# A change to a kernel

A Trainium2 kernel in raw Bass. Each change is traced through the code before it is run; then its result is given, and at the end why.

## The inputs

From the reference program:

~~~python
kernel_name = 'mk_cond_resid_d1_seqx_r2_6301cc'
_drawn_inputs = setup_inputs
def setup_inputs(seed: int=0):
    np.random.seed(seed)
    _w = jnp.asarray
    def _rec_inputs():
        import jax
        import jax.numpy as jnp
        _rk = jax.random.key(seed)
        x = -0.0002928 + 1 * jax.random.normal(jax.random.fold_in(_rk, 1), (8, 512, 512), jnp.float32)
        _lenS = 512 - jax.random.randint(jax.random.fold_in(_rk, 7), (8,), 0, max(1, 512 // 4) + 1, jnp.int32)
        _lenS2 = 512 - jax.random.randint(jax.random.fold_in(_rk, 8), (8,), 0, max(1, 512 // 4) + 1, jnp.int32)
        cond_1024 = 0.0061147 + 1.02565 * jax.random.normal(jax.random.fold_in(_rk, 11), (8, 512), jnp.float32)
        return (x, cond_1024)
    x, cond_1024 = _rec_inputs()
    def _L0_cond_setup():
        import jax, jax.numpy as jnp
        import numpy as np
        D_MODEL = 512
        NUM_HEADS = 16
        HEAD_DIM = D_MODEL // NUM_HEADS
        def _split_heads(t):
            B, S, _ = t.shape
            return t.reshape(B, S, NUM_HEADS, HEAD_DIM).transpose(0, 2, 1, 3)
        key = jax.random.key(seed)
        ks = jax.random.split(key, 8)
        B, S = (4, 512)
        scale = 1.0 / np.sqrt(D_MODEL)
        return {'x': jax.random.normal(ks[0], (B, S, D_MODEL), jnp.float32), 'tokens': jax.random.normal(ks[1], (B, 1, D_MODEL), jnp.float32), 'Wq': jax.random.normal(ks[2], (D_MODEL, D_MODEL), jnp.float32) * scale, 'bq': jnp.zeros((D_MODEL,), jnp.float32), 'Wk': jax.random.normal(ks[3], (D_MODEL, D_MODEL), jnp.float32) * scale, 'bk': jnp.zeros((D_MODEL,), jnp.float32), 'Wv': jax.random.normal(ks[4], (D_MODEL, D_MODEL), jnp.float32) * scale, 'bv': jnp.zeros((D_MODEL,), jnp.float32)}
    _L0_cond_all = _L0_cond_setup()
    _L0_cond_in = {k: v for k, v in _L0_cond_all.items() if k in ('Wq', 'bq', 'Wk', 'bk', 'Wv', 'bv')}
    del _L0_cond_all
    return {'x': x, 'cond_1024': cond_1024, 'L0_cond_Wq': _L0_cond_in['Wq'], 'L0_cond_bq': _L0_cond_in['bq'], 'L0_cond_Wk': _L0_cond_in['Wk'], 'L0_cond_bk': _L0_cond_in['bk'], 'L0_cond_Wv': _L0_cond_in['Wv'], 'L0_cond_bv': _L0_cond_in['bv']}
def setup_inputs(seed=0):
    import zlib
    import numpy as np
    out = dict(_drawn_inputs(seed))
    spreads = {'L0_cond_bq': (0.0, 0.38), 'L0_cond_bk': (0.0, 0.8), 'L0_cond_bv': (0.0, 0.1)}
    factors = {}
    for name, (base, spread) in spreads.items():
        noise = np.random.default_rng([zlib.crc32(name.encode()), seed]).standard_normal(out[name].shape)
        drawn = base * np.exp(spread * noise) if base else spread * noise
        out[name] = jnp.asarray(drawn.astype(out[name].dtype))
    for name, factor in factors.items():
        out[name] = (out[name] * factor).astype(out[name].dtype)
    return out
~~~

## The kernel

This version passes the check below. Parts that the changes do not touch are left out, as marked.

~~~python
from contextlib import ExitStack
import concourse.bass as bass
from concourse import mybir
F32 = mybir.dt.float32
F32R = mybir.dt.float32r
ALU = mybir.AluOpType
ACT = mybir.ActivationFunctionType
AXX = mybir.AxisListType.X
P = 128
B, S, D = 8, 512, 512
H, HD = 16, 32
KC = D // P
G = B * KC
NSLOT = 3
NB = 2
SLOTS = 16
SCALE = float(HD) ** -0.5
FIN = 4
HALF = S // 2
WARM, V_AHEAD, Q_LO_BEHIND, OPENING = 4, 8, 22, 25
FIRST_ORDER = ((0, 0, 6), (1, 0, 3), (0, 6, 12), (1, 3, 12))
FIRST_MAXIMA = (0, 1, 1, 1, 2, 1, 1, 1, 1, 1, 1, 1, 1, 1, 1, 1)
MAX_LEAD = 9
FIRST_PROJ = (1, 2, 3, 3, 3, 3, 3, 2, 2, 2, 2, 2, 2, 2, 2, 2)
PROJ = (1, 1, 2, 2, 3, 3, 3, 3, 3, 3, 3, 2, 2, 2, 2, 1)
VALUES_AT, TOTALS_BEHIND = 1, 1
TURN_AT = 8
V_AT, X_COND_AT, X_AT, Q_HI_AT, K_HI_AT = 6, 2, 4, 10, 16
Q_LO_AT, K_LO_AT = 11, 17
FINISH_AT = (1, 1, 1, 1)
SUMS_AT = (4, 6)
BIAS_AT = 3
EARLY = 7
MAXIMA = ((1, 1, 1, 2, 1, 0, 2, 0, 1, 1, 1, 1, 2, 1, 0, 2),
# ... lines 35 to 39 left out
LATE = (("q", 28), ("k", 28), ("q", 29), ("k", 29), ("q", 30), ("k", 30), ("q", 31), ("k", 31),
        ("v", 28), ("v", 29), ("v", 30), ("v", 31))
LATE_PROJ = ((1, 0, 3, 4, 4, 3, 3, 3, 0, 4, 1, 2, 3, 1, 2, 4),
             (0, 0, 4, 0, 4, 4, 1, 5, 1, 3, 1, 3, 2, 1, 1, 1),
             (2, 1, 5, 2, 4, 3, 2, 4, 4, 0, 3, 3, 1, 2, 1, 1),
             (1, 0, 1, 1, 2, 1, 2, 2, 1, 1, 1, 1, 1, 1, 1, 1),
             (1, 1, 1, 1, 1, 0, 2, 1, 1, 1, 1, 1, 1, 1, 1, 1),
             (1, 1, 1, 0, 0, 0, 0, 0, 0, 0, 0, 0, 0, 0, 0, 0))
LATE_HI = ((4, 10), (15, 22), (31, 34), (39, 43))
LATE_LO = ((5, 13), (16, 24), (32, 34), (40, 47))
LATE_V = (50, 59, 72, 83)
VALUES_AT_END = ((29, 5), (30, 4), (30, 8), (30, 12), (31, 1), (31, 6), (31, 12))
END_TURN_AT = (5, 7)
END_BANKS = ((2, 5, 3), (2, 8, 4))
ALONE_29, ALONE_30 = (3,), (2, 3)
LAST_ORDER = (2, 0, 3)
def cond_attention(nc, xT, condT, wqT, wkT, wvT, biasT, outT):
    with ExitStack() as ctx:
        def sb(name, shape, dt=F32):
            return ctx.enter_context(nc.sbuf_tensor(name, shape, dt))
        def sem(name):
            return ctx.enter_context(nc.semaphore(name))
        Qs = sb("Qs", [P, NSLOT, 4, S], F32R)
        Ks = sb("Ks", [P, NSLOT, 4, S], F32R)
        Pt = sb("Pt", [P, KC, 4, S])
        A = sb("A", [P, 4, S])
        room = nc.sbuf_base
        sb("weights", [P, 6, KC, D])
        after = room + 4 * 4 * KC * D
# ... lines 69 to 77 left out
        V = sb("V", [P, 2, KC, D])
# ... lines 79 to 81 left out
        res = sb("res", [P, S])
        rr = sb("rr", [P, S])
        ot = sb("ot", [P, S])
        rc = sb("rc", [P, 16])
# ... lines 86 to 95 left out
        b2 = sb("b2", [P, 2, KC])
        vb = sb("vb", [P, KC, B])
        bank = [ctx.enter_context(nc.psum_tensor(f"bank{i}", [P, 512], F32)) for i in range(8)]
        MXB = bank[0:2]
        STB = bank[2:4]
        OB = bank[4:6]
        RB = bank[6:8]
# ... lines 103 to 110 left out
        d_res = sem("d_res")
        d_res_last = sem("d_res_last")
        d_out = sem("d_out")
        p_sel = sem("p_sel")
# ... lines 115 to 135 left out
        v_lo = sem("v_lo")
        v_mx = sem("v_mx")
        v_mt = sem("v_mt")
        v_mp = sem("v_mp")
        v_s = sem("v_s")
        v_f = sem("v_f")
        v_cs = sem("v_cs")
        v_mh = sem("v_mh")
        v_ml = sem("v_ml")
        a_rb = sem("a_rb")
        v_h = sem("v_h")
        p_h = sem("p_h")
        t_tc = sem("t_tc")
        t_vb = sem("t_vb")
        t_pj = sem("t_pj")
        t_vj = sem("t_vj")
        t_mx = sem("t_mx")
        t_st = sem("t_st")
        t_pv = sem("t_pv")
        t_l = sem("t_l")
        wdram = [wqT, wkT, wvT]
        wraw = [Pt[:, 0, :, :], Pt[:, 1, :, :], V[:, 1, :, :]]
        xraw = Pt[:, 3, :, :]
        turns = {}
        AHEAD = {("q", 1): STB[0], ("k", 1): STB[1]}
        def ring_bank(use):
            return AHEAD[use] if use in AHEAD else RB[turns[use] % NB]
        def freed(use):
            kind, g = use
            return {"q": (v_lo, 2 * g + 1), "k": (v_lo, 2 * g + 2), "v": (a_v, g + 1)}[kind]
        def v_bank():
            return ring_bank(("v", G - 1))
        def other_bank():
            return ring_bank(("v", G - 2))
# ... lines 170 to 179 left out
        def st_bank(u):
            i = st_bank_of[u]
            return STB[i] if i < 2 else v_bank() if i == 2 else MXB[1]
        def o_bank(g):
            return {G - 3: other_bank(), G - 2: OB[1], G - 1: OB[0]}[g] if g >= G - 3 else OB[g % 2]
        def sums_bank():
            return o_bank(G - 3)
        def hi_part(qk, g):
            return A[:, qk, :].bitcast(F32R) if g == 1 else hi[:, qk, :]
        def lo_part(qk, g):
            return A[:, 2 + qk, :].bitcast(F32R) if g == 1 else lo[:, qk, :]
        def parts_before(g):
            return {0: None, 1: None, 2: 0}.get(g, g - 1)
        def stack_home(g):
            if g < G - 4:
                return g % NSLOT, g // NSLOT + 1
            return (NSLOT, 1) if g == G - 4 else ((g - 4) % NSLOT, (g - 4) // NSLOT + 2)
        def stack_before(g):
            return g - NSLOT if g < G - 4 else g - 4
        def stack_landed(e, qk, g):
            home, n = stack_home(g)
            e.wait_ge(d_st[home][qk], 16 * (3 * n + (n - 1 if qk == 0 else 0)))
        def stacked(qk, g):
            home, _ = stack_home(g)
            return (Xh, Xl)[qk][:, 0, :, :] if home == NSLOT else (Qs, Ks)[qk][:, home, :, :]
        def maxima_at(t, n):
            return FIRST_MAXIMA[n] if t == 0 else 1 if t < G - EARLY else MAXIMA[t - (G - EARLY)][n] if t < G - 1 else 0
        def exponentials(g):
            return Pt2 if g in (G - 3, G - 1) else Pt
        def added_up(g):
            return {G - 4: V[:, 0, :, :], G - 3: A2[:, :, :], G - 1: V[:, 0, :, :]}.get(g, A[:, :, :])
        def alone_of(g):
            return {G - 3: ALONE_29, G - 2: ALONE_30}[g]
        def parts_before_end(g):
            return sum(len(alone_of(i)) + 1 for i in (G - 3, G - 2) if i <= g)
        def additions(g, kc):
            return 3 * g + kc - sum(len(alone_of(i)) for i in (G - 3, G - 2) if i < g)
        def res_rows(g):
            i = g - (G - 4)
            return (hi, lo)[i // 2][:, i % 2, :].bitcast(F32) if i >= 0 else res[:, :]
        def out_rows(g):
            return ends[:, g - (G - 4), :] if g >= G - 4 else ot[:, :]
        def st_unit(g, kc, j):
            return SLOTS * g + 4 * kc + j + 1
        def finished(g, i):
            return FIN * g + i
        def due(t, n, at, ahead, first=0):
            g = t - at // SLOTS + ahead
            return g if n == at % SLOTS and first <= g < G else None
        def projected(t, n, at, late_at):
            for g in (t + 3, t + 2):
                if 3 <= g < G - 4 and SLOTS * (g - 3) + at == SLOTS * t + n:
                    return g
            for g, slot in enumerate(late_at, G - 4):
                if SLOTS * (G - EARLY) + slot == SLOTS * t + n:
                    return g
            return None
        def tensor_program(e):
            order = []
            def take(use):
                if use in AHEAD:
                    return ring_bank(use)
                turns[use] = len(order)
                order.append(use)
                if len(order) > NB:
                    e.wait_ge(*freed(order[-1 - NB]))
                return ring_bank(use)
            def x_wait(b, kc):
                if b == 0:
                    e.wait_ge(v_x, kc + 1)
                else:
                    e.wait_ge(p_x, KC * (b - 1) + kc + 1)
            def project_qk(qk, g, n):
                b, c = divmod(g, KC)
                kc, i = divmod(n, 3)
                use = ("qk"[qk], g)
                if n == 0:
# ... lines 257 to 270 left out
            def weights_wait(qk, c, i):
                if i == 0:
                    e.wait_ge(a_w, 2 * c + qk + 1)
                elif i == 2 and c < 2:
                    e.wait_ge(v_w, 2 * c + qk + 1)
                elif i == 2:
                    e.wait_ge(p_w, KC + 2 * (c - 2) + qk + 1)
            def warm_up():
                e.wait_ge(v_c, 1)
                for i in range(WARM):
                    e.matmul(MXB[0][:, 0:256], res[:, 0:P], res[:, 0:256], start=True, stop=True)
            def condition():
                e.wait_ge(p_cT, 1)
                for kc in range(KC):
                    e.wait_ge(d_w[2][kc], 16)
                for kc in range(KC):
                    m = e.matmul(OB[1][32 * kc:32 * kc + 32, :], cT[:, kc, :], wraw[2][:, kc, :], start=True, stop=True)
                m.then_inc(t_tc, 1)
            def condition_sum(bk):
                e.wait_ge(p_sel, 5)
                e.wait_ge(a_tc, 1)
                for c in range(KC):
                    for j in range(4):
                        m = e.matmul(bk[32 * j:32 * j + 32, 32 + c * B:32 + (c + 1) * B],
                                     rr[:, c * P + 32 * j:c * P + 32 * j + 32], sel[:, 0:B], start=True, stop=True)
                m.then_inc(t_vb, 1)
# ... lines 297 to 311 left out
            def project(kind, g, n):
                if kind == "v":
                    project_v(g, n)
                else:
                    project_qk("qk".index(kind), g, n)
            def maxima(u, total=None):
                g, m = divmod(u, SLOTS)
                qc, j = divmod(m, 4)
                q, k = stacked(0, g), stacked(1, g)
                if u >= 2:
                    e.wait_ge(v_mx, u - 1)
                if total is not None:
                    e.wait_ge(v_f, finished(total, 1))
                if m == 0:
                    stack_landed(e, 0, g)
# ... lines 327 to 334 left out
            def scores(g, n):
                kc, j = divmod(n, 4)
                q, k = stacked(0, g), stacked(1, g)
                if n == 0:
# ... lines 339 to 344 left out
                elif st_bank_of[u] == 2:
                    e.wait_ge(a_v, G)
                else:
                    e.wait_ge(v_mx, SLOTS * G)
                e.matmul(st_bank(u)[:, :], k[:, j, kc * P:(kc + 1) * P], q[:, j, :],
                         start=True, stop=True).then_inc(t_st, 1)
            def values(g, chunks):
                b, c = divmod(g, KC)
                if 0 in chunks:
                    if g == G - 3:
                        e.wait_ge(v_ml, 1)
                    elif g >= G - 2:
                        e.wait_ge(v_f, finished(g - 3, FIN))
                    elif g >= 2:
                        e.wait_ge(v_f, finished(g - 2, FIN))
                if g == 1 and 0 in chunks:
                    e.wait_ge(v_vb, 1)
                for kc in chunks:
                    if c == 0:
                        e.wait_ge(a_v, KC * b + kc + 1)
                    e.wait_ge(a_e, st_unit(g, kc, 3))
                    for j in range(4):
                        h = 4 * c + j
                        m = e.matmul(o_bank(g)[32 * j:32 * j + 32, :], V[:, b % 2, kc, h * HD:(h + 1) * HD],
                                     exponentials(g)[:, kc, j, :], start=(kc == 0), stop=(kc == KC - 1))
                    m.then_inc(t_pv, 1)
            def totals(g, bk):
                e.wait_ge(v_s, 2 * (g + 1))
                for j in range(4):
                    m = e.matmul(bk[32 * j:32 * j + 32, 0:16], sel[:, :], part_sums[:, g % 2, j, :],
                                 start=True, stop=True)
                m.then_inc(t_l, 1)
            def end_totals(g):
                e.wait_ge(v_mx, SLOTS * G)
                e.wait_ge(v_f, finished(g - 1, 1))
                totals(g, MXB[0])
            def chunk_totals(g):
                e.wait_ge(v_f, finished(g - 1, 1))
                e.wait_ge(v_cs, 2 * parts_before_end(g))
                first = parts_before_end(g - 1)
                for i in range(first, parts_before_end(g)):
                    for j in range(4):
                        m = e.matmul(MXB[0][32 * j:32 * j + 32, 0:16], sel[:, :], chunks_sums[:, i, j, :],
                                     start=(i == first), stop=(i == parts_before_end(g) - 1))
                m.then_inc(t_l, 1)
            def last_sums(parts):
                g = G - 1
                for kc in parts:
                    if kc == LAST_ORDER[0]:
                        e.wait_ge(v_f, finished(G - 3, FIN))
                    if kc == 0:
                        e.wait_ge(p_a, additions(G - 1, 1))
                    else:
                        e.wait_ge(a_e, st_unit(g, kc, 3))
                    for j in range(4):
                        m = e.matmul(sums_bank()[32 * j:32 * j + 32, :], ones[:, :],
                                     added_up(g)[:, j, :] if kc == 0 else exponentials(g)[:, kc, j, :],
                                     start=(kc == LAST_ORDER[0]), stop=(kc == LAST_ORDER[-1]))
                if LAST_ORDER[-1] in parts:
                    m.then_inc(t_l, 1)
            warm_up()
            for qk, n0, n1 in FIRST_ORDER:
# ... lines 407 to 424 left out
            for t in range(G):
# ... lines 426 to 432 left out
                for n in range(SLOTS):
                    scores(t, n)
                    count = 0
                    if t < G - EARLY:
                        count = (PROJ if t else FIRST_PROJ)[n]
                    elif t < G - 1:
                        count = LATE_PROJ[t - (G - EARLY)][n]
                    todo = work[done:done + count]
                    done += len(todo)
                    for m in range(maxima_at(t, n)):
                        if m > 0:
# ... lines 444 to 469 left out
                    elif (t, n) == VALUES_AT_END[3]:
                        values(G - 3, (2,))
                        end_totals(G - 4)
                        values(G - 3, (3,))
                    elif (t, n) == VALUES_AT_END[4]:
                        values(G - 2, (0, 1))
                    elif (t, n) == VALUES_AT_END[5]:
                        values(G - 2, (2,))
                        chunk_totals(G - 3)
                        values(G - 2, (3,))
                    elif (t, n) == VALUES_AT_END[6]:
                        values(G - 1, (0, 1))
            last_sums(LAST_ORDER[:1])
            chunk_totals(G - 2)
            last_sums(LAST_ORDER[1:])
            values(G - 1, (2, 3))
        def scalar_program(e):
            def w_hi(qk, c):
                e.wait_ge(d_w[qk][c], 16)
                e.activation(Wh[:, qk, c, :], wraw[qk][:, c, :], ACT.Copy).then_inc(a_w, 1)
            def wv_hi(kc):
                e.wait_ge(d_w[2][kc], 16)
                e.activation(Wvh[:, kc, :], wraw[2][:, kc, :], ACT.Copy).then_inc(a_wv, 1)
            def x0_hi(kc):
                e.wait_ge(d_x0[kc], 16)
                e.activation(Xh[:, 0, kc, :], xraw[:, kc, :], ACT.Identity, bias=cond[:, kc, 0:1]).then_inc(a_x, 1)
            def x_cond(b, kc):
                n = KC * (b - 1) + kc
                x = xr[:, n % 2, :]
                e.wait_ge(d_x[n % 2], 16 * (n // 2 + 1))
                e.activation(x, x, ACT.Identity, bias=cond[:, kc, b:b + 1]).then_inc(a_xc, 1)
            def x_hi(b, kc):
                n = KC * (b - 1) + kc
                e.wait_ge(a_xc, n + 1)
                if b >= 2 and kc == 0:
                    e.wait_ge(t_pj, 2 * KC * (b - 1))
                    e.wait_ge(t_vj, KC * (b - 1))
                e.activation(Xh[:, b % 2, kc, :], xr[:, n % 2, :], ACT.Copy).then_inc(a_x, 1)
            def copy_part():
                e.wait_ge(t_tc, 1)
                e.activation(rr[:, :], OB[1][:, :], ACT.Copy).then_inc(a_tc, 1)
            def qk_hi(qk, g):
                b, c = divmod(g, KC)
                e.wait_ge(t_pj, 2 * g + qk + 1)
                if qk == 0 and g == 0:
                    e.wait_ge(v_b2, 1)
                if (before := parts_before(g)) is not None:
                    stack_landed(e, qk, before)
                e.activation(hi_part(qk, g), ring_bank(("qk"[qk], g))[:, :], ACT.Identity,
                             bias=b2[:, qk, c:c + 1]).then_inc(a_hi, 1)
            def v_copy(g):
                b, c = divmod(g, KC)
                e.wait_ge(t_vj, g + 1)
                if b >= 2 and c == 0:
                    e.wait_ge(t_pv, KC * KC * (b - 1))
                e.activation(V[:, b % 2, c, :], ring_bank(("v", g))[:, :], ACT.Copy).then_inc(a_v, 1)
            def exps(g, n):
                kc, j = divmod(n, 4)
                u = SLOTS * g + n
                if n == 0 and g == G - 3:
                    e.wait_ge(t_pj, 2 * G)
                elif j == 0 and g >= 1 and g != G - 3:
                    before = g - 1 if g < G - 3 else g - 2
                    e.wait_ge(t_pv, KC * before + kc + 1)
                    if before == G - 3 and kc in ALONE_29:
                        e.wait_ge(v_cs, 2)
                    else:
                        e.wait_ge(p_a, additions(before, max(kc, 1)))
                if g == 0 and j == 3 and kc < 2:
                    e.wait_ge(p_w, KC + 3 + kc)
                e.wait_ge(t_st, u + 1)
                e.activation(exponentials(g)[:, kc, j, :], st_bank(u)[:, :], ACT.Exp, scale=SCALE).then_inc(a_e, 1)
            e.dma_start(cond[:, :, :], condT).then_inc(d_c, 16)
            e.wait_ge(v_c, 1)
            e.activation(rc[:, :], res[:, 0:16], ACT.Copy)
            e.wait_ge(d_c, 16)
            x0_hi(0)
            w_hi(0, 0)
            x0_hi(1)
            w_hi(1, 0)
            x0_hi(2)
            x0_hi(3)
            w_hi(0, 1)
            qk_hi(0, 0)
            w_hi(1, 1)
# ... lines 555 to 570 left out
            v_copy(2)
            x_cond(1, 2)
            x_hi(1, 2)
            qk_hi(0, 2)
            e.wait_ge(v_mt, 1)
            rows = stacked(0, 0)[96:98, :, :].rearrange("h j (q a i) -> h (j q) a i", a=4, i=32)
            for a in (2, 3):
                e.dma_start(rows[:, :, a, :].bitcast(F32), mt[32 * a:32 * a + 32, 0, :]).then_inc(d_mr[0], 16)
            qk_hi(1, 2)
            for t in range(G):
                for n in range(SLOTS):
                    exps(t, n)
                    if (g := projected(t, n, V_AT, LATE_V)) is not None:
                        v_copy(g)
                    if (g := due(t, n, X_COND_AT, 3, 3)) is not None and g + KC < G:
                        x_cond(g // KC + 1, g % KC)
                    if (g := due(t, n, X_AT, 3, 3)) is not None and g + KC < G:
                        x_hi(g // KC + 1, g % KC)
                    if (g := projected(t, n, Q_HI_AT, [at[0] for at in LATE_HI])) is not None:
                        qk_hi(0, g)
                    if (g := projected(t, n, K_HI_AT, [at[1] for at in LATE_HI])) is not None:
                        qk_hi(1, g)
            g = G - 1
            b, c = divmod(g, KC)
            half = res_rows(g)[:, 0:HALF]
            e.wait_ge(d_res_last, 64)
            e.activation(half, half, ACT.Identity, bias=vb[:, c, b:b + 1]).then_inc(a_rb, 1)
            e.wait_ge(p_h, 1)
            e.dma_start(outT[b, c * P:(c + 1) * P, 0:HALF], out_rows(g)[:, 0:HALF]).then_inc(d_out, 16)
        def vector_program(e):
            def w_lo(qk, c):
                e.wait_ge(a_w, 2 * c + qk + 1)
                e.tensor_tensor(Wl[:, qk, c, :], wraw[qk][:, c, :], Wh[:, qk, c, :].bitcast(F32),
                                ALU.subtract).then_inc(v_w, 1)
            def x0_lo(kc):
                e.wait_ge(a_x, kc + 1)
                e.scalar_tensor_tensor(Xl[:, 0, kc, :], xraw[:, kc, :], cond[:, kc, 0:1], Xh[:, 0, kc, :].bitcast(F32),
                                       ALU.add, ALU.subtract).then_inc(v_x, 1)
            def no_maxima(sl):
                e.memset(Qs[96:128, sl, :, :].bitcast(F32), 0.0).then_inc(v_z, 1)
            def value_bias(bk):
                e.wait_ge(t_vb, 1)
                e.tensor_tensor(vb[:, :, :], bqk[:, 2, :].unsqueeze(2).to_broadcast([P, KC, B]),
                                bk[:, 32:32 + KC * B].rearrange("p (c b) -> p c b", b=B), ALU.subtract).then_inc(v_vb, 1)
            def qk_lo(qk, g):
                b, c = divmod(g, KC)
                if qk == 0 and g == 0:
                    e.wait_ge(v_b2, 1)
                e.wait_ge(a_hi, 2 * g + qk + 1)
                if (before := parts_before(g)) is not None:
                    stack_landed(e, qk, before)
                e.scalar_tensor_tensor(lo_part(qk, g), ring_bank(("qk"[qk], g))[:, :], b2[:, qk, c:c + 1],
                                       hi_part(qk, g).bitcast(F32), ALU.add, ALU.subtract).then_inc(v_lo, 1)
            def row_maxima(u):
                g, m = divmod(u, SLOTS)
                qc, j = divmod(m, 4)
                if m == 0 and g >= 2:
                    e.wait_ge(p_ml, g - 1)
                e.wait_ge(t_mx, u + 1)
                e.reduce_max(mf[:, g % 2, 4 * j + qc:4 * j + qc + 1], MXB[u % 2][:, :], AXX).then_inc(v_mx, 1)
            def last_parts():
                e.wait_ge(v_mx, SLOTS * G)
                e.wait_ge(v_mt, G - 2)
                m, g = other_bank()[:, 0:16], G - 1
                e.wait_ge(a_v, G - 1)
                e.tensor_copy(m, mf[:, g % 2, :]).then_inc(v_mp, 1)
                e.wait_ge(v_mp, 1)
                e.tensor_copy(mx[:, g % 2, 0:16], m).then_inc(v_mh, 1)
                e.wait_ge(v_mh, 1)
                e.tensor_tensor(mx[:, g % 2, 16:32], m, mx[:, g % 2, 0:16].bitcast(F32),
                                ALU.subtract).then_inc(v_ml, 1)
            def maxima_turned(g):
                if g < G - 1:
                    e.wait_ge(p_ml, g + 1)
                else:
                    e.wait_ge(v_ml, 1)
                if g >= 2:
                    e.wait_ge(d_mr[g % 2], 64 * (g // 2))
                e.transpose(mt[:, g % 2, :], mx[:, g % 2, :].bitcast(F32)).then_inc(v_mt, 1)
            def key_sums(g, i):
                if i == 0:
                    e.wait_ge(p_a, additions(g, 3))
                    if g >= 2:
                        e.wait_ge(t_l, g - 1)
                e.tensor_reduce(part_sums[:, g % 2, 2 * i:2 * i + 2, :].rearrange("p j n -> p (j n)"),
                                added_up(g)[:, 2 * i:2 * i + 2, :].rearrange("p j (n i) -> p (j n) i", i=32), AXX, ALU.add,
                                apply_transpose=True).then_inc(v_s, 1)
            def sums_inverted(g, bk):
                e.wait_ge(t_l, g + 1)
                if g >= 1:
                    e.wait_ge(v_f, finished(g - 1, FIN))
                e.reciprocal(rc[:, :], bk[:, 0:16]).then_inc(v_f, 1)
            def last_sums_inverted():
                g = G - 1
                e.wait_ge(t_l, g + 1)
                e.wait_ge(v_f, finished(g - 1, FIN))
                e.transpose(rr[:, :], sums_bank()[:, :]).then_inc(v_s, 1)
                e.wait_ge(v_s, 2 * (G - 3) + 1)
                e.reciprocal(rc[:, :], rr[:, :].rearrange("p (n i) -> p n i", i=32)[:, :, 0]).then_inc(v_f, 1)
            def chunk_sums(g, n):
                alone = alone_of(g)
                i = parts_before_end(g - 1) + n
                if n < len(alone):
                    e.wait_ge(a_e, st_unit(g, alone[n], 3))
                    of = exponentials(g)[:, alone[n], :, :]
                else:
                    e.wait_ge(p_a, additions(g, 3 - len(alone)))
                    of = added_up(g)
                for h in (0, 2):
                    e.tensor_reduce(chunks_sums[:, i, h:h + 2, :].rearrange("p j n -> p (j n)"),
                                    of[:, h:h + 2, :].rearrange("p j (n i) -> p (j n) i", i=32), AXX, ALU.add,
                                    apply_transpose=True).then_inc(v_cs, 1)
            def inverse_turned(g):
                e.wait_ge(v_f, finished(g, 1))
                e.transpose(rr[:, :].rearrange("p (n i) -> p n i", i=32),
                            rc[:, :].unsqueeze(2).to_broadcast([P, 16, 32])).then_inc(v_f, 1)
            def normalised(g):
                O = o_bank(g)
                e.wait_ge(v_f, finished(g, 2))
                e.wait_ge(t_pv, KC * (g + 1))
                e.tensor_tensor(O[:, :], O[:, :], rr[:, :], ALU.mult).then_inc(v_f, 1)
            def added(g):
                O = o_bank(g)
                b, c = divmod(g, KC)
                e.wait_ge(v_f, finished(g, 3))
                if g == 0:
                    e.wait_ge(v_vb, 1)
                if g < G - 4:
                    e.wait_ge(d_res, 16 * (g + 1))
                else:
                    e.wait_ge(d_res_last, 64)
                if 1 <= g < G - 4:
                    e.wait_ge(d_out, 16 * g)
                e.scalar_tensor_tensor(out_rows(g), O[:, :], vb[:, c, b:b + 1], res_rows(g),
                                       ALU.add, ALU.add).then_inc(v_f, 1)
            def last_finished():
                g = G - 1
                O, out = o_bank(g), out_rows(g)
                b, c = divmod(g, KC)
                e.wait_ge(v_f, finished(g, 2))
                e.wait_ge(t_pv, KC * (g + 1))
                e.tensor_tensor(out[:, 0:HALF], O[:, 0:HALF], rr[:, 0:HALF], ALU.mult).then_inc(v_h, 1)
                e.tensor_tensor(O[:, HALF:S], O[:, HALF:S], rr[:, HALF:S], ALU.mult).then_inc(v_f, 1)
                e.wait_ge(v_f, finished(g, 3))
                e.wait_ge(d_res_last, 64)
                e.scalar_tensor_tensor(out[:, HALF:S], O[:, HALF:S], vb[:, c, b:b + 1], res_rows(g)[:, HALF:S],
                                       ALU.add, ALU.add).then_inc(v_f, 1)
            def finish(g, bk):
                sums_inverted(g, bk)
                inverse_turned(g)
                normalised(g)
                added(g)
            e.memset(res[:, 0:256], 0.0).then_inc(v_c, 1)
            e.memset(cT[:, :, :], 0.0).then_inc(v_c, 1)
            e.memset(ones[:, :], 1.0).then_inc(v_c, 1)
            no_maxima(0)
            e.wait_ge(d_c, 16)
            x0_lo(0)
            w_lo(0, 0)
            x0_lo(1)
            w_lo(1, 0)
            x0_lo(2)
            x0_lo(3)
            e.wait_ge(d_b, 16)
            e.tensor_tensor(b2[:, :, :], bqk[:, 0:2, :], bqk[:, 0:2, :], ALU.add).then_inc(v_b2, 1)
            w_lo(0, 1)
            qk_lo(0, 0)
# ... lines 738 to 751 left out
            for t in range(G - 1):
                for n in range(SLOTS):
                    if (t, n) == (1, BIAS_AT):
                        value_bias(OB[1])
                    for _ in range(maxima_at(t, n)):
                        row_maxima(u)
                        u += 1
                    if t < G - 2 and (g := due(t, n, TURN_AT if t < G - 4 else END_TURN_AT[t - (G - 4)], 1, 1)) is not None:
                        maxima_turned(g)
                    if (g := projected(t, n, Q_LO_AT, [at[0] for at in LATE_LO])) is not None:
                        qk_lo(0, g)
                    if t < G - 3 and (g := due(t, n, FINISH_AT[0], -2)) is not None:
                        sums_inverted(g, MXB[u % 2])
                    if t < G - 3 and (g := due(t, n, FINISH_AT[1], -2)) is not None:
                        inverse_turned(g)
                    if t < G - 3 and (g := due(t, n, FINISH_AT[2], -2)) is not None:
                        normalised(g)
                    if t < G - 3 and (g := due(t, n, FINISH_AT[3], -2)) is not None:
                        added(g)
                    if (g := projected(t, n, K_LO_AT, [at[1] for at in LATE_LO])) is not None:
                        qk_lo(1, g)
                    if (t, n) == VALUES_AT_END[0]:
                        finish(G - 5, MXB[u % 2])
                    if t < G - 3 and (g := due(t, n, SUMS_AT[0], -1)) is not None:
                        key_sums(g, 0)
                    if t < G - 3 and (g := due(t, n, SUMS_AT[1], -1)) is not None:
# ... lines 778 to 793 left out
        def pool_program(e):
            def w_lo(c):
                for qk in (0, 1):
                    e.wait_ge(a_w, 2 * c + qk + 1)
                    e.tensor_tensor(Wl[:, qk, c, :], wraw[qk][:, c, :], Wh[:, qk, c, :].bitcast(F32),
                                    ALU.subtract).then_inc(p_w, 1)
            def x_lo(b, kc):
                n = KC * (b - 1) + kc
                e.wait_ge(a_x, KC + n + 1)
                e.tensor_tensor(Xl[:, b % 2, kc, :], xr[:, n % 2, :], Xh[:, b % 2, kc, :].bitcast(F32),
                                ALU.subtract).then_inc(p_x, 1)
            def parts(g):
                e.wait_ge(v_mx, SLOTS * (g + 1))
                if g >= 2:
                    e.wait_ge(v_mt, g - 1)
                e.tensor_copy(mx[:, g % 2, 0:16], mf[:, g % 2, :]).then_inc(p_mh, 1)
                e.wait_ge(p_mh, g + 1)
                e.tensor_tensor(mx[:, g % 2, 16:32], mf[:, g % 2, :], mx[:, g % 2, 0:16].bitcast(F32),
                                ALU.subtract).then_inc(p_ml, 1)
            def add(g, kc):
                if kc == 1 and g == 0:
                    for qk in (0, 1):
                        e.wait_ge(d_st[1][qk], 16 * 3)
                if kc == 1 and g == G - 4:
                    e.wait_ge(t_pv, KC * (G - KC))
                elif kc == 1 and g == G - 3:
                    e.wait_ge(t_vj, G)
                elif kc == 1 and g == G - 2:
                    e.wait_ge(v_s, 2 * (G - 4))
                elif kc == 1 and g == G - 1:
                    e.wait_ge(v_s, 2 * (G - 3))
                elif kc == 1 and g >= 1:
                    e.wait_ge(v_s, 2 * g)
                if kc > 1:
                    e.wait_ge(p_a, additions(g, kc - 1))
                e.wait_ge(a_e, st_unit(g, kc, 3))
                sums, ex = added_up(g), exponentials(g)
                e.tensor_tensor(sums, ex[:, 0, :, :] if kc == 1 else sums, ex[:, kc, :, :], ALU.add).then_inc(p_a, 1)
            e.memset(sel[:, :], 0.0).then_inc(p_sel, 1)
            for j in range(4):
                e.wait_ge(p_sel, j + 1)
                e.affine_select(out=sel[:, :], in_=sel[:, :], compare_op=ALU.not_equal, fill=1.0, base=-32 * j,
                                pattern=[[-1, 32]], channel_multiplier=1).then_inc(p_sel, 1)
            e.wait_ge(p_sel, 5)
            for sl in range(NSLOT):
                e.memset(Ks[96:128, sl, :, :].bitcast(F32), -1.0).then_inc(p_ks, 1)
            e.wait_ge(p_ks, NSLOT)
            e.wait_ge(d_c, 16)
            e.wait_ge(v_c, 2)
            e.tensor_copy(cT[:, :, 0:B], cond[:, :, :]).then_inc(p_cT, 1)
            for kc in range(KC):
# ... lines 845 to 853 left out
            for t in range(G - 3):
                if t >= 1:
                    add(t - 1, 3)
                b, kc = divmod(t + 3, KC)
                if b + 1 < B:
                    x_lo(b + 1, kc)
                parts(t + 1)
                add(t, 1)
                add(t, 2)
            parts(G - 2)
            add(G - 4, 3)
            add(G - 3, 1)
            add(G - 3, 2)
            add(G - 2, 1)
            add(G - 1, 1)
            half = out_rows(G - 1)[:, 0:HALF]
            e.wait_ge(a_rb, 1)
            e.wait_ge(v_h, 1)
            e.tensor_tensor(half, half, res_rows(G - 1)[:, 0:HALF], ALU.add).then_inc(p_h, 1)
        def sync_program(e):
            def w(i, n):
                e.dma_start(wraw[i][:, n, :], wdram[i][n]).then_inc(d_w[i][n], 16)
            def load_x0(kc):
                e.dma_start(xraw[:, kc, :], xT[0, kc * P:(kc + 1) * P, :]).then_inc(d_x0[kc], 16)
            def stack(qk, g):
                sl, _ = stack_home(g)
                dst = stacked(qk, g)
                if g >= NSLOT and g != G - 4 and qk == 0:
                    e.wait_ge(t_st, SLOTS * (stack_before(g) + 1))
# ... lines 883 to 893 left out
            def maxima_rows(g):
                if g >= NSLOT and g != G - 4:
                    e.wait_ge(t_st, SLOTS * (stack_before(g) + 1))
                e.wait_ge(v_mt, g + 1)
                rows = stacked(0, g)[96:98, :, :].rearrange("h j (q a i) -> h (j q) a i", a=4, i=32)
                for a in range(4 if g > 0 else 2):
                    e.dma_start(rows[:, :, a, :].bitcast(F32),
                                mt[32 * a:32 * a + 32, g % 2, :]).then_inc(d_mr[g % 2], 16)
            def load_x(b, kc):
                n = KC * (b - 1) + kc
                if n >= 2:
                    e.wait_ge(p_x, n - 1)
                e.dma_start(xr[:, n % 2, :], xT[b, kc * P:(kc + 1) * P, :]).then_inc(d_x[n % 2], 16)
            def load_res(g):
                b, c = divmod(g, KC)
                if g >= G - 4:
                    for qk in (0, 1):
                        stack_landed(e, qk, G - 1)
                elif g >= 1:
                    e.wait_ge(v_f, finished(g - 1, FIN))
                e.dma_start(res_rows(g), xT[b, c * P:(c + 1) * P, :]).then_inc(d_res if g < G - 4 else d_res_last, 16)
            def store(g):
                b, c = divmod(g, KC)
                e.wait_ge(v_f, finished(g, FIN))
                e.dma_start(outT[b, c * P:(c + 1) * P, :], out_rows(g)).then_inc(d_out, 16)
            load_x0(0)
            w(0, 0)
            load_x0(1)
            w(1, 0)
            load_x0(2)
            load_x0(3)
            e.dma_start(bqk[:, :, :], biasT).then_inc(d_b, 16)
            w(0, 1)
            w(1, 1)
            for n in range(KC):
                w(2, n)
# ... lines 930 to 944 left out
            for t in range(G - 3):
                b, kc = divmod(t + 3, KC)
                if b + 1 < B and t >= 1:
                    load_x(b + 1, kc)
# ... lines 949 to 965 left out
                maxima_rows(t + 1)
                if t == G - EARLY:
                    stack(1, t + 3)
            load_res(G - 5)
            maxima_rows(G - 2)
            for g in range(G - 4, G):
                load_res(g)
            maxima_rows(G - 1)
            for g in range(G - 5, G - 1):
                store(g)
            g = G - 1
            b, c = divmod(g, KC)
            e.wait_ge(v_f, finished(g, FIN))
            e.dma_start(outT[b, c * P:(c + 1) * P, HALF:S], out_rows(g)[:, HALF:S]).then_inc(d_out, 16)
            e.wait_ge(d_out, 16 * (G + 1))
        block = ctx.enter_context(nc.Block())
        @block.tensor
        def _(e):
            tensor_program(e)
        @block.scalar
        def _(e):
            scalar_program(e)
        @block.vector
        def _(e):
            vector_program(e)
        @block.gpsimd
        def _(e):
            pool_program(e)
        @block.sync
        def _(e):
            sync_program(e)
def kernel(x, cond_1024, L0_cond_Wq, L0_cond_bq, L0_cond_Wk, L0_cond_bk, L0_cond_Wv, L0_cond_bv):
    import numpy as np
    import concourse.bacc as bacc
    from concourse.bass_utils import run_bass_kernel_spmd
    def rows(a):
        return np.ascontiguousarray(np.asarray(a))
    def heads_inner(a):
        a = np.asarray(a)
        return a.reshape(KC, 4, HD, -1).transpose(0, 2, 1, 3).reshape(a.shape)
    def chunks(a):
        return a.reshape(KC, P, KC, P).transpose(2, 1, 0, 3).reshape(KC, P, D)
    biases = [heads_inner(L0_cond_bq), heads_inner(L0_cond_bk), np.asarray(L0_cond_bv)]
    arrays = {
        "xT": rows(np.asarray(x).transpose(0, 2, 1)),
        "condT": rows(np.asarray(cond_1024).T.reshape(KC, P, B).transpose(1, 0, 2)),
        "wqT": rows(chunks(heads_inner(L0_cond_Wq).T)),
        "wkT": rows(chunks(heads_inner(L0_cond_Wk).T)),
        "wvT": rows(np.asarray(L0_cond_Wv).T.reshape(KC, P, D)),
        "biasT": rows(np.stack([np.asarray(v).reshape(KC, P).T for v in biases], axis=1)),
    }
    nc = bacc.Bacc("TRN2", target_bir_lowering=False, num_devices=1)
    args = [nc.dram_tensor(n, a.shape, mybir.dt.from_np(a.dtype), kind="ExternalInput").ap()
            for n, a in arrays.items()]
    out = nc.dram_tensor("outT", (B, D, S), F32, kind="ExternalOutput").ap()
# ... lines 1021 to 1024 left out
~~~

## The check

Each version is built for the chip and then run in the instruction-level simulator with its race detector on. The run must end, and the outputs must be finite and agree with the reference within bounds. A version can fail by a data race, a semaphore race, a deadlock, NaN or inf, wrong values, a read of memory that it has not written, or a refusal by the build. The simulator fills memory that was never written with NaN and refuses most reads of bytes that still belong to an earlier tile.

## Change 1, to the kernel above

~~~diff
--- before.py
+++ after.py
@@ -52,7 +52,9 @@
 END_TURN_AT = (5, 7)
 END_BANKS = ((2, 5, 3), (2, 8, 4))
 ALONE_29, ALONE_30 = (3,), (2, 3)
-LAST_ORDER = (2, 0, 3)
+BY_POOL = (29, 30)
+ROW_BIAS_AT = ((30, 13), (31, 4))
+LAST_ORDER = (2, 3, 0)
 def cond_attention(nc, xT, condT, wqT, wkT, wvT, biasT, outT):
     with ExitStack() as ctx:
         def sb(name, shape, dt=F32):
@@ -145,6 +147,7 @@
         a_rb = sem("a_rb")
         v_h = sem("v_h")
         p_h = sem("p_h")
+        p_o = sem("p_o")
         t_tc = sem("t_tc")
         t_vb = sem("t_vb")
         t_pj = sem("t_pj")
@@ -222,7 +225,9 @@
         def st_unit(g, kc, j):
             return SLOTS * g + 4 * kc + j + 1
         def finished(g, i):
-            return FIN * g + i
+            return FIN * g + i - sum(1 for late in BY_POOL if late < g)
+        def ended(g):
+            return finished(g, FIN - 1 if g in BY_POOL else FIN)
         def due(t, n, at, ahead, first=0):
             g = t - at // SLOTS + ahead
             return g if n == at % SLOTS and first <= g < G else None
@@ -354,9 +359,9 @@
                     if g == G - 3:
                         e.wait_ge(v_ml, 1)
                     elif g >= G - 2:
-                        e.wait_ge(v_f, finished(g - 3, FIN))
+                        e.wait_ge(v_f, ended(g - 3))
                     elif g >= 2:
-                        e.wait_ge(v_f, finished(g - 2, FIN))
+                        e.wait_ge(v_f, ended(g - 2))
                 if g == 1 and 0 in chunks:
                     e.wait_ge(v_vb, 1)
                 for kc in chunks:
@@ -391,7 +396,7 @@
                 g = G - 1
                 for kc in parts:
                     if kc == LAST_ORDER[0]:
-                        e.wait_ge(v_f, finished(G - 3, FIN))
+                        e.wait_ge(v_f, finished(G - 3, 3))
                     if kc == 0:
                         e.wait_ge(p_a, additions(G - 1, 1))
                     else:
@@ -479,9 +484,9 @@
                         values(G - 2, (3,))
                     elif (t, n) == VALUES_AT_END[6]:
                         values(G - 1, (0, 1))
-            last_sums(LAST_ORDER[:1])
+            last_sums(LAST_ORDER[:2])
             chunk_totals(G - 2)
-            last_sums(LAST_ORDER[1:])
+            last_sums(LAST_ORDER[2:])
             values(G - 1, (2, 3))
         def scalar_program(e):
             def w_hi(qk, c):
@@ -539,6 +544,10 @@
                     e.wait_ge(p_w, KC + 3 + kc)
                 e.wait_ge(t_st, u + 1)
                 e.activation(exponentials(g)[:, kc, j, :], st_bank(u)[:, :], ACT.Exp, scale=SCALE).then_inc(a_e, 1)
+            def row_bias(g, rows):
+                b, c = divmod(g, KC)
+                e.wait_ge(d_res_last, 64)
+                e.activation(rows, rows, ACT.Identity, bias=vb[:, c, b:b + 1]).then_inc(a_rb, 1)
             e.dma_start(cond[:, :, :], condT).then_inc(d_c, 16)
             e.wait_ge(v_c, 1)
             e.activation(rc[:, :], res[:, 0:16], ACT.Copy)
@@ -580,6 +589,9 @@
             for t in range(G):
                 for n in range(SLOTS):
                     exps(t, n)
+                    for g, at in zip(BY_POOL, ROW_BIAS_AT):
+                        if (t, n) == at:
+                            row_bias(g, res_rows(g))
                     if (g := projected(t, n, V_AT, LATE_V)) is not None:
                         v_copy(g)
                     if (g := due(t, n, X_COND_AT, 3, 3)) is not None and g + KC < G:
@@ -592,9 +604,7 @@
                         qk_hi(1, g)
             g = G - 1
             b, c = divmod(g, KC)
-            half = res_rows(g)[:, 0:HALF]
-            e.wait_ge(d_res_last, 64)
-            e.activation(half, half, ACT.Identity, bias=vb[:, c, b:b + 1]).then_inc(a_rb, 1)
+            row_bias(g, res_rows(g)[:, 0:HALF])
             e.wait_ge(p_h, 1)
             e.dma_start(outT[b, c * P:(c + 1) * P, 0:HALF], out_rows(g)[:, 0:HALF]).then_inc(d_out, 16)
         def vector_program(e):
@@ -658,12 +668,12 @@
             def sums_inverted(g, bk):
                 e.wait_ge(t_l, g + 1)
                 if g >= 1:
-                    e.wait_ge(v_f, finished(g - 1, FIN))
+                    e.wait_ge(v_f, ended(g - 1))
                 e.reciprocal(rc[:, :], bk[:, 0:16]).then_inc(v_f, 1)
             def last_sums_inverted():
                 g = G - 1
                 e.wait_ge(t_l, g + 1)
-                e.wait_ge(v_f, finished(g - 1, FIN))
+                e.wait_ge(v_f, ended(g - 1))
                 e.transpose(rr[:, :], sums_bank()[:, :]).then_inc(v_s, 1)
                 e.wait_ge(v_s, 2 * (G - 3) + 1)
                 e.reciprocal(rc[:, :], rr[:, :].rearrange("p (n i) -> p n i", i=32)[:, :, 0]).then_inc(v_f, 1)
@@ -688,7 +698,7 @@
                 O = o_bank(g)
                 e.wait_ge(v_f, finished(g, 2))
                 e.wait_ge(t_pv, KC * (g + 1))
-                e.tensor_tensor(O[:, :], O[:, :], rr[:, :], ALU.mult).then_inc(v_f, 1)
+                e.tensor_tensor(out_rows(g) if g in BY_POOL else O[:, :], O[:, :], rr[:, :], ALU.mult).then_inc(v_f, 1)
             def added(g):
                 O = o_bank(g)
                 b, c = divmod(g, KC)
@@ -719,7 +729,8 @@
                 sums_inverted(g, bk)
                 inverse_turned(g)
                 normalised(g)
-                added(g)
+                if g not in BY_POOL:
+                    added(g)
             e.memset(res[:, 0:256], 0.0).then_inc(v_c, 1)
             e.memset(cT[:, :, :], 0.0).then_inc(v_c, 1)
             e.memset(ones[:, :], 1.0).then_inc(v_c, 1)
@@ -829,6 +840,10 @@
                 e.wait_ge(a_e, st_unit(g, kc, 3))
                 sums, ex = added_up(g), exponentials(g)
                 e.tensor_tensor(sums, ex[:, 0, :, :] if kc == 1 else sums, ex[:, kc, :, :], ALU.add).then_inc(p_a, 1)
+            def add_rows(g):
+                e.wait_ge(a_rb, BY_POOL.index(g) + 1)
+                e.wait_ge(v_f, finished(g, 3))
+                e.tensor_tensor(out_rows(g), out_rows(g), res_rows(g), ALU.add).then_inc(p_o, 1)
             e.memset(sel[:, :], 0.0).then_inc(p_sel, 1)
             for j in range(4):
                 e.wait_ge(p_sel, j + 1)
@@ -866,8 +881,10 @@
             add(G - 3, 2)
             add(G - 2, 1)
             add(G - 1, 1)
+            add_rows(G - 3)
+            add_rows(G - 2)
             half = out_rows(G - 1)[:, 0:HALF]
-            e.wait_ge(a_rb, 1)
+            e.wait_ge(a_rb, len(BY_POOL) + 1)
             e.wait_ge(v_h, 1)
             e.tensor_tensor(half, half, res_rows(G - 1)[:, 0:HALF], ALU.add).then_inc(p_h, 1)
         def sync_program(e):
@@ -910,11 +927,14 @@
                     for qk in (0, 1):
                         stack_landed(e, qk, G - 1)
                 elif g >= 1:
-                    e.wait_ge(v_f, finished(g - 1, FIN))
+                    e.wait_ge(v_f, ended(g - 1))
                 e.dma_start(res_rows(g), xT[b, c * P:(c + 1) * P, :]).then_inc(d_res if g < G - 4 else d_res_last, 16)
             def store(g):
                 b, c = divmod(g, KC)
-                e.wait_ge(v_f, finished(g, FIN))
+                if g in BY_POOL:
+                    e.wait_ge(p_o, BY_POOL.index(g) + 1)
+                else:
+                    e.wait_ge(v_f, ended(g))
                 e.dma_start(outT[b, c * P:(c + 1) * P, :], out_rows(g)).then_inc(d_out, 16)
             load_x0(0)
             w(0, 0)
@@ -975,7 +995,7 @@
                 store(g)
             g = G - 1
             b, c = divmod(g, KC)
-            e.wait_ge(v_f, finished(g, FIN))
+            e.wait_ge(v_f, ended(g))
             e.dma_start(outT[b, c * P:(c + 1) * P, HALF:S], out_rows(g)[:, HALF:S]).then_inc(d_out, 16)
             e.wait_ge(d_out, 16 * (G + 1))
         block = ctx.enter_context(nc.Block())
~~~

### Trace

1. Hunks in diff order.
- Constants: `BY_POOL = (29, 30)`, `ROW_BIAS_AT = ((30, 13), (31, 4))`, `LAST_ORDER` from (2, 0, 3) to (2, 3, 0).
- New semaphore `p_o`.
- `finished` loses one count per earlier late group; `ended` is new.
- `values`: waits become `ended(g-3)` and `ended(g-2)`.
- `last_sums`: first wait becomes `finished(G - 3, 3)`, guarding `sums_bank()`.
- Tensor tail: `last_sums` splits as [:2] and [2:] around `chunk_totals(G - 2)`.
- Scalar: `row_bias` on `res_rows` at two slots of the loop and in the tail, counted on `a_rb`.
- Vector: `ended` in `sums_inverted` and `last_sums_inverted`; `normalised` writes `out_rows` (`ends`) for 29 and 30; `finish` skips `added` for those.
- Pool: `add_rows(29)` and `add_rows(30)` on `p_o`; the final `a_rb` wait becomes 3.
- Sync: `ended` in `load_res`; `store` waits on `p_o` for 29 and 30; the last wait uses `ended`.

2. Count of `v_f`. Groups 0..28 give 4 each, so 116. `finish(29)` now gives 3: 117, 118, 119. `finished(29, i)` is 116 + i, and `ended(29)` is 119. `finished(30, i)` is 120 + i - 1 = 119 + i, so 120, 121, 122; `ended(30)` is 122. `finished(31, i)` is 124 + i - 2 = 122 + i. Group 31 gives 123 (reciprocal), 124 (`inverse_turned`), 125 (second-half multiply), 126 (final add). `ended(31)` is 126. Every number is reached. For g up to 28, `ended` equals the old expression. All `v_f` increments are Vector's, so no other engine can meet these waits. The calls for 28..30 lie in left-out lines 778-793. The edited `finish` is the printed route to them; a direct hidden call of `added(29)` cannot be excluded or assumed.

3. `rc` and `rr` reuse. `sums_inverted(30)` waits 119, after `normalised(29)`; it overwrites `rc`, whose reader `inverse_turned(29)` made count 118. `inverse_turned(30)` writes `rr` after count 120, past the multiply that read it. `last_sums_inverted` writes `rr` after `ended(30)` = 122, past `normalised(30)`. Closed by explicit semaphore waits.

4. `normalised(29)` writes `ends[:, 1, :]` without the `d_res_last` wait that `added(29)` had. Could these bytes still belong to something else, given that the layout lines are left out? On Vector it follows `sums_inverted(29)`, which waits `ended(28)` = 116, hence `added(28)`, hence `d_res_last` 64. It also waits `t_pv` 120, from `values(29, (3,))`, which TensorE issues after all projections (latest slot 83 from t=25 is t=30, n=3; that value chunk is at (30,8)). So the old ordering is carried transitively. `normalised(30)` writes `ends[:, 2, :]` later still. Operands are one PSUM input, one SBUF input and an SBUF fp32 output: legal for Vector.

5. PSUM reuse. `sums_bank()` is `o_bank(29)`. Is `finished(G - 3, 3)` = 119 enough for overwriting? Group 29's only remaining reader of that bank is the multiply that makes 119; the addition now works in SBUF. Enough. Bank `OB[0]` for `values(31)` waits `ended(28)` = 116, unchanged. `chunk_totals(30)` waits `finished(29, 1)` = 117, past the reciprocal's read of `MXB[0]`.

6. `LAST_ORDER`. First call has parts (2, 3): kc 2 carries `start`, kc 3 neither flag; 0 is not in the parts, so `t_l` is untouched. `chunk_totals(30)` raises `t_l` to 31 in another bank. The second call has kc 0 with `stop`, waits `p_a` `additions(31, 1)` = 94 - 3 = 91, and raises `t_l` to 32. Pool's count: 87 through group 28, 89 after 29, 90 after 30, 91 after `add(G - 1, 1)`. Each 32-partition quadrant gets one starting matmul, so the accumulation holds across the interruption by the other bank.

7. Can kc 3 before `chunk_totals(30)` deadlock? It needs `a_e` 512, all exponentials. `exps(31, 12)` waits `t_pv` 120 (issued at (30,8)), `v_cs` 2 (group 29's chunk sum), and `t_st` from scores issued earlier. `exps(31, 8)` waits `p_a` `additions(29, 2)` = 89. None needs `t_l` 31 or `finish(30)`. The wait for 119 needs `t_l` 30, from `chunk_totals(29)` at (31,6), before the tail. Pool reaches 91 before its new `add_rows`, whose waits therefore cannot hold back `add`. No cycle in printed lines.

8. Scalar now stalls at (30,13) on `d_res_last` 64. Do the loads depend on later scalar work? Sync issues `load_res(28..31)` after `maxima_rows(30)`, which `scores(30)` needs; its `v_mt` 31 comes from Vector at t=29, n=7. The loads then wait for stack 31. Its parts come from slots 39, 43, 40, 47 from t=25, that is by t=27, n=15. `stack` is partly left out, but `stack_before(31)` = 27, so its printed `t_st` wait is 448, reached at t=27. `load_res(27)` waits `ended(26)` = 108, from t=28. All precede (30,13), so the wait ends.

9. Data of `row_bias`. `res_rows(29)` is `hi[:, 1, :]`, 30 is `lo[:, 0, :]`, 31 is `lo[:, 1, :]`. The wait for 64 covers all four loads in full, so the shared semaphore is safe. `vb` has no direct `v_vb` wait here; `values(1, ...)` waits `v_vb`, and scalar has long waited for later `t_pv` counts, so the write is ordered. `added(28)` reads `hi[:, 0, :]`, disjoint. The final half touches columns 0..255 of `lo[:, 1, :]`, while Vector reads 256..511. The function is Identity, which the Trainium skill's table-set list treats as filler present in every set beside Exp.

10. Pool `add_rows`. `a_rb` counts run 1 (29), 2 (30), 3 (half of 31), on one engine in that order; Pool waits 1, 2, 3. `add_rows(29)` waits 119, `add_rows(30)` waits 122, so the product in `ends` has landed. Operands are all SBUF fp32; the Trainium skill forbids Pool PSUM, and none is touched. After them `v_h` is waited for; Vector makes it without needing `p_o`. No cycle.

11. Stores. `store(29)` waits `p_o` 1 and `store(30)` waits 2, increments on the Pool additions themselves. `store(27)` and `store(28)` wait 112 and 116. `d_out` totals 31 whole rows plus two halves, 33 × 16, equal to `16 * (G + 1)`. The result is still product + (residual + bias), only associated differently.

12. Weighing: the riskiest new access is the earlier write of `ends[:, 1, :]`; `e.wait_ge(v_f, ended(g - 1))` in `sums_inverted` closes it by putting it after `added(28)`. Counts, the bank hand-over and the tail order close as well. No fault is found in printed lines; the residual doubt is left-out Vector code around `finish`. The forecast is a pass.

Verdict before the run: it passes the check (chance of passing: 90 in 100).

### Result

The version passed the check.

## Why change 1 passed

A near version failed with a data race:

~~~text
PsumBankConflict: PSUM bank conflict (core 0): DVE READ(bank0) and the earlier PE WRITE(bank0) both use PSUM bank 0, partitions 0-31, and nothing orders them: the earlier instruction is PE instruction #2849 and engine DVE is only synchronized with PE instructions through #2840.
Prior Instruction I-4504 :  PE Matmult out=[dt.float32@bank0_set:[[512, 32], [1, 16]]] in=[dt.float32@chunks_sums_set+256:[[320, 128], [1, 16]], dt.float32@sel_set:[[32, 128], [1, 32]]] start_tensor_calc=False stop_tensor_calc=True tile_size=(128, 32) tile_position=(0, 0) 
[cut]
~~~

From that version to this one:

~~~diff
--- before.py
+++ after.py
@@ -55,5 +55,5 @@
 BY_POOL = (29, 30)
 ROW_BIAS_AT = ((30, 13), (31, 4))
-LAST_ORDER = (2, 0, 3)
+LAST_ORDER = (2, 3, 0)
 def cond_attention(nc, xT, condT, wqT, wkT, wvT, biasT, outT):
     with ExitStack() as ctx:
@@ -485,6 +485,7 @@
                     elif (t, n) == VALUES_AT_END[6]:
                         values(G - 1, (0, 1))
-            last_sums(LAST_ORDER)
+            last_sums(LAST_ORDER[:2])
             chunk_totals(G - 2)
+            last_sums(LAST_ORDER[2:])
             values(G - 1, (2, 3))
         def scalar_program(e):
~~~

The easiest place to break is `t_l`, which counts increments without saying which matmuls made them. Vector's `sums_inverted(30, bk)` waits `t_l` for 31 and then reads the bank that `chunk_totals(30)` writes, `MXB[0]`, bank 0. So the 31st increment must come from `chunk_totals(30)`.

By the code, `last_sums` increments only `if LAST_ORDER[-1] in parts`. Here `last_sums(LAST_ORDER[:2])` has parts (2, 3), without 0, and adds nothing. `chunk_totals(G - 2)` then makes 31, and `last_sums(LAST_ORDER[2:])` makes 32.

The near version called `last_sums(LAST_ORDER)` whole, before `chunk_totals(G - 2)`. The 31st increment then came from the sums in another bank, so Vector was released early. The message fits: the unordered PE instruction #2849 multiplies `chunks_sums` with `sel` into bank 0, partitions 0-31, with stop set, while DVE is synchronized only through #2840. The reading instruction is not printed; `sums_inverted(30)` is the likely one.

The kernel before the change was protected by the same split, `[:1]` and `[1:]`. By the code, the reorder to (2, 3, 0) is not what protects: with (2, 0, 3) split at 2 the increment would also come last (not run).

On a chip. No chip run of this version is shown, and a pass in the simulator leaves that open.

The trace in hindsight. The forecast was right. Step 6 decided it: parts (2, 3) leave `t_l` alone, so 31 belongs to `chunk_totals(30)` and 32 to the last sums. It did not tie that to the wait in `sums_inverted(30)`, and step 12 ranked the write of `ends` as riskier.

One false basis, step 4: "after all projections (latest slot 83". Slot 83 in `LATE_V` places Scalar's `v_copy`; TensorE's projections follow `LATE_PROJ`, whose last nonzero entries are at t=30, n=0 to 2. Both precede that value chunk, so the order stands. Steps 4 and 7 also misplace the chunk: `values(G - 3, (3,))` is called at `VALUES_AT_END[3]`, which is (30,12), not (30,8). That is still before t=31, so no conclusion changes.

Steps 2, 4 and 8 lean on left-out lines: the `finish` calls, the layout of `ends`, and `stack`. The pass settles these for the simulator's schedule.

To carry over. When a tail is reordered around a counting semaphore, check for each wait value which instruction makes that increment and whether it is the one whose bank the waiter reads or, on TensorE, a later matmul.
